# A change to a kernel

A Trainium2 kernel in raw Bass. Each change is traced through the code before it is run; then its result is given, and at the end why.

## The inputs

The reference program's inputs, by name, type and shape:

~~~text
x: float32 [4, 256, 128]
ctx_1024: float32 [4, 1601, 128]
mask_Bx1xSxS2_if1: int32 [4, 1, 256, 1601]
L0_xattn_Wqkv: float32 [384, 128]
L0_xattn_Wout: float32 [128, 128]
L0_xattn_b_out: float32 [128]
L0_xattn_Wgate: float32 [128, 128]
L0_xattn_b_gate: float32 [128]
L0_xattn_gamma: float32 [128]
L0_xattn_beta: float32 [128]
L0_ffn_weight: float32 [128, 128]
L0_ffn_aux_weight1: float32 [128, 128]
L0_ffn_aux_weight2: float32 [128, 128]
L0_ffn_bias: float32 [128]
L1_xattn_wq: float32 [128, 128]
L1_xattn_bq: float32 [128]
L1_xattn_wk: float32 [128, 128]
L1_xattn_bk: float32 [128]
L1_xattn_wv: float32 [128, 128]
L1_xattn_bv: float32 [128]
L1_xattn_wo: float32 [128, 128]
L1_xattn_bo: float32 [128]
L1_ffn_gate_W: float32 [128, 8]
L1_ffn_gate_b: float32 [8]
L1_ffn_expert_W: float32 [8, 128, 128]
L1_ffn_expert_b: float32 [8, 128]
~~~

## The kernel

This version passes the check below. Parts that the changes do not touch are left out, as marked.

~~~python
from contextlib import ExitStack, contextmanager
import concourse.bass as bass
from concourse import mybir
import numpy as np
NB, SQ, SK, D = 4, 256, 1601, 128
H, HD = 16, 8
E = 8
NT = NB * SQ
TS = 124
KT = (SK + TS - 1) // TS
LAST = SK - TS * (KT - 1)
ROWS = SK // KT
SKP = TS * KT
HG = 4
NG = H // HG
BASIS, WIN = 128, 12
TERMS = [(0, 0), (0, 1), (1, 0), (1, 1), (0, 2), (2, 0)]
# ... lines 18 to 26 left out
VC = HD + 1
# ... lines 28 to 42 left out
def stage(nc, G, carried=()):
    used = list(carried)
    def sem(name):
        used.append(nc.alloc_semaphore(name=f"{name}_again"))
        return used[-1]
    G["sem"] = sem
# ... lines 49 to 51 left out
CHUNKS = [(0, 1), (1, 5), (5, 9), (9, KT)]
NC = len(CHUNKS)
CHUNK_KEYS = [(TS * t0, min(TS * t1, SK)) for t0, t1 in CHUNKS]
LOW, HIGH = 6, 7
EPS = 1e-5
KEY_STEPS = [1 + (t1 - t0 + 1) // 2 for t0, t1 in CHUNKS]
LATE = ("wout", "wout_t", "wgate", "ffn_wt", "ffn_a1t", "ffn_a2", "L1_wq", "L1_wo")
COLUMNS = ("b_out", "b_gate", "b_ffn", "bq", "bk", "bv", "bo")
class SideBanks:
# ... lines 61 to 63 left out
    def fill(self, bank, *what):
        self.fillings[bank] += 1
        self.number[(bank, *what)] = self.fillings[bank]
        return self.fillings[bank]
# ... lines 68 to 74 stand in the diff
    if j == 0:
        first = {2: (0, 2), 8: (0, 3), 24: (1, 0), 28: (1, 1), 40: (1, 2), 46: (1, 3)}
    elif j < NB - 1:
        first = {at: (j + 1, n) for n, at in enumerate((10, 14, 20, 26) if j == 1 else (8, 12, 18, 26))}
    else:
        return None
    for at, (b, n) in first.items():
        if slot - at in KEY_OFFSETS[:key_steps(b, n)]:
# ... lines 83 to 95 stand in the diff
    return (34, 38, 42) if j == NB - 1 else (30, 34, 38) if j == NB else (26, 30, 34)
SPREAD_X_AT = ((0, 14), (0, 17))
QUERIES_AT = ((0, 15), (0, 18))
TURN_RSTD_AT = {(0, 22): 1, (1, 6): 2, (2, 6): 3}
CENTRE_X_AT = ((0, 20), (0, 34))
# ... lines 101 to 114 stand in the diff
    return range(first, first + ahead), range(first + ahead, first + ahead + after)
# ... lines 116 to 122 stand in the diff
def expert_at(j, slot):
    steps = (8, 10, 22, 24, 34, 38, 42, 46)
    return steps.index(slot) if j > NB and slot in steps else None
def main_path(nc, G):
    ps, checks = G["ps"], G["checks"]
    kst, qst, ident, ones_mean = G["k_side"], G["q_side"], G["ident"], G["ones_mean"]
    UB, NJ = KT * NG, 2 * NB
    with ExitStack() as ctx:
# ... lines 131 to 133 left out
        def sem(name):
            sems.append(nc.alloc_semaphore(name=name))
            return sems[-1]
# ... lines 137 to 140 left out
        def prob_slot(u):
            return u % 4 if u < WIDE_FROM * UB else (u - WIDE_FROM * UB) % 7
# ... lines 143 to 191 left out
        KW = max(k1 - k0 for k0, k1 in CHUNK_KEYS)
        k0_all, k1 = sb("k0", [128, 3, KW]), sb("k1", [128, 2, KW])
        ka, kb = k0_all[:, 0:2, :], k0_all[:, 2, :]
        kp0, kp1 = sb("k0_parts", [128, 2, 3, KW], BF16), sb("k1_parts", [128, 2, 3, KW], BF16)
        v1s = sb("v1", [128, 2, 4, H, VC])
        with ExitStack() as tables:
            k_table = tables.enter_context(nc.sbuf_tensor("k_table_sb", [128, 2 * SK], F32))
# ... lines 199 to 208 left out
        side = SideBanks()
        made, seen = ({bank: sem(f"side{bank}_{what}") for bank in (LOW, HIGH)} for what in ("filled", "read"))
        (x_in, xrest_in, xtok_in, xtok_rest_in, w0_in, beta_in, ident_in, wk1_in, q_tab_in, pick_in, q2_in, late_in, expert_in, r_out, r_in, rt_in, tok_all_in,
         v0_out, q0_out, q_in, k1_in, v1_in, shift_in, shift2_in, mask_in, out_sem) = (sem(n) for n in (
            "x_in", "x_rest_in", "x_tok_in", "x_tok_rest_in", "w0_in", "beta_in", "ident_in", "wk1_in", "q_tab_in", "pick_in", "q2_in", "late_in",
            "expert_in", "r_out", "r_in", "rt_in", "tok_all_in", "v0_out", "q0_out", "q_in", "k1_in", "v1_in", "shift_in", "shift2_in", "mask_in", "out_sem"))
        tok_in, ct_in = ([sem(f"{a}_in{n}") for n in range(NC)] for a in ("tok", "ct"))
        table_in = [sem(f"table_in{n}") for n in range(NC)]
        bias_in = [sem(f"bias_in{n}") for n in range(3)]
        k_in = [sem(f"k_in{n}") for n in range(NC)]
# ... lines 219 to 225 stand in the diff
            "xq_ready", "q_cosd", "q_sind", "q_full", "q_hi", "q_rest", "q_mid", "q_lo", "residual_added", "w_scaled"))
        (bn_done, aggr_done, var_done, rs_ready, cn_ready, r_spread, k0_full, hi0, rest0, mid0, lo0, rest1, mid1, lo1) = (sem(n) for n in (
            "bn_done", "aggr_done", "var_done", "rs_ready", "cn_ready", "r_spread", "k0_full", "hi0", "rest0", "mid0", "lo0",
            "rest1", "mid1", "lo1"))
        (scores_ready, probs_ready, probs_used, sums_copied, mask_seen, zeroed, den_ready, den_below, den_inside, batch_done,
         all_inside, checked) = (sem(n) for n in (
            "scores_ready", "probs_ready", "probs_used", "sums_copied", "mask_seen", "zeroed", "den_ready", "den_below", "den_inside",
            "batch_done", "all_inside", "checked"))
        (resid, post_aggr, post_var, post_normed, ffn_done, post_pow, o_diff, gated, q1_full, q1_hi, q1_rest, q1_mid, q1_lo, bz_summed,
         folds, gate_exp, gate_step, expert_sum) = (sem(n) for n in (
            "residual", "post_aggr", "post_var", "post_normed", "ffn_done", "post_pow", "o_diff", "gated", "q1_full", "q1_hi", "q1_rest",
            "q1_mid", "q1_lo", "bz_summed", "folds", "gate_exp", "gate_step", "expert_sum"))
        first_made, first_seen = sem("first_sample"), sem("first_maxima")
        (e_stats, e_aggr, e_var, gw_centred, last_made, last_scaled, last_sum, last_added, last_step, rank_step, prs_halved, comb_ready,
         comb_r_ready) = (sem(n) for n in (
            "e_stats", "e_aggr", "e_var", "gate_w_centred", "last_made", "last_scaled", "last_sum", "last_added", "last_step", "rank_step",
            "prs_halved", "comb_ready", "comb_r_ready"))
        y_done = [sem(f"y_done{t}") for t in range(TT)]
        least_ready, lowest_ready = sem("least_ready"), sem("lowest_ready")
        QL = 16 * len(TERMS)
# ... lines 246 to 268 left out
        def late_chunk(b, n):
            return NC * (b - LATE_FROM) + n
# ... lines 271 to 281 left out
        def tensor_program(pe):
# ... lines 283 to 304 left out
            def spread_rstd(bank, n):
                for t in range(*CHUNKS[n]):
                    r = rows_of(t)
                    at = TS * (t - CHUNKS[n][0])
# ... lines 309 to 342 left out
            def keys(b, n, k):
                (t0, t1), (k_0, k_1) = CHUNKS[n], CHUNK_KEYS[n]
                w = k_1 - k_0
                if k == 0:
                    pe.wait_ge(cn_ready, NC * b + n + 1)
# ... lines 348 to 371 left out
            def second_layer_keys(b, n, what):
                k_0, k_1 = CHUNK_KEYS[n]
                pe.wait_ge(ct_late_in, 16 * (b - LATE_FROM + 1))
                if "k1" in what:
                    fill(HIGH, "k1", b, n)
                    pe.matmul(ps[:, HIGH, 0:k_1 - k_0], wk1[:], ct[:, k_0:k_1], start=True, stop=True).then_inc(made[HIGH], 1)
                if "v1" in what:
                    fill(LOW, "v1", b, n)
                    one_layer_values(LOW, n, 1).then_inc(made[LOW], 1)
            def sample(j, c):
                if c == 0:
                    pe.wait_ge(q_in, QL * (j + 1))
                    if j < NB:
                        pe.wait_ge(k_in[0], QL * (j + 1))
                    else:
                        pe.wait_ge(k1_in, QL * (j - NB + 1))
# ... lines 388 to 412 left out
            def scores(u):
                j, t, g = u // UB, u % UB // NG, u % NG
                bias, n = j < NB, [t0 for t0, _ in CHUNKS].index(t) if t in [t0 for t0, _ in CHUNKS] else None
                width = rows_of(t)
                at = slice(TS * t, TS * t + width)
                if u >= 2:
                    pe.wait_ge(probs_ready, u - 1)
                if u % UB == 0:
# ... lines 421 to 428 stand in the diff
                    if t:
                        pe.wait_ge(far_k_in[(0, 1, 5).index(t)], 32)
                if bias and g == 0 and t % 2 == 0 and t:
                    pe.wait_ge(far_q_in[query_slot(j, run)], far_queries(j, run))
                    if run == 1:
                        pe.wait_ge(q2_in, QL * (j + 1))
                        pe.wait_ge(shift2_in, 32 * (j + 1))
                banks = (2 * (u % 2), 2 * (u % 2) + 1)
                for i in range(2):
                    for half, bank in enumerate(banks):
                        rows = slice(HALF * half, HALF * half + HALF)
                        last = pe.matmul(ps[0:width, bank, SQ * i:SQ * (i + 1)], kst[rows, j % 2, 2 * g + i, at],
                                         qst[rows, query_slot(j, run), 2 * g + i, :], start=i == 0, stop=True, skip_group_check=True)
                if bias:
                    for half, bank in enumerate(banks):
                        rows = slice(HALF * half, HALF * half + HALF)
                        last = pe.matmul(ps[0:width, bank, :].rearrange("p (i n) -> p i n", n=SQ)[:, :, first_near(run):first_near(run) + NEAR],
                                         G["bias_w"][rows, at], near[rows, t:t + 1, :].broadcast_to((HALF, 2, NEAR)),
                                         start=False, stop=True, skip_group_check=True)
                last.then_inc(scores_ready, 1)
            def values(u):
                j, t, g = u // UB, u % UB // NG, u % NG
# ... lines 451 to 458 left out
                if j >= NB and t == 0 and g == 0:
                    pe.wait_ge(v1_in, 16 * (j - NB + 1))
# ... lines 461 to 466 left out
                last.then_inc(probs_used, 1)
# ... lines 468 to 647 left out
            for u in range(0, NJ * UB, 2):
                j, pair = u // UB, u % UB // 2
# ... lines 650 to 678 left out
        def sync_program(sp):
# ... lines 680 to 685 left out
            def store_rstd(b):
                sp.wait_ge(rs_ready, b + NC)
                sp.dma_start(G["r_dram"][b].rearrange("(p t) -> p t", t=KT), rs_row[:]).then_inc(r_out, 16)
            def load_rstd(b):
                sp.wait_ge(r_out, 16 * b)
                sp.wait_ge(made[LOW], side.of(LOW, "k0", b - 1, NC - 1))
                sp.dma_start(cn[:], G["r_dram"][b:b + 1, 0:SK].broadcast_to((128, SK))).then_inc(r_in, 16)
# ... lines 693 to 697 left out
            def place_keys(b, n, which=(0, 1, 2)):
                c, s = NC * b + n, n % 2
                k_0, k_1 = CHUNK_KEYS[n]
                if n == 0 and b > 1:
                    sp.wait_ge(scores_ready, UB * (b - 1))
# ... lines 703 to 707 left out
            def load_queries_of(j):
# ... lines 709 to 712 left out
                if j > 1:
                    sp.wait_ge(scores_ready, UB * (j - 1))
                    sp.wait_ge(q_in, QL * j)
                place_queries(j, 0, q_in)
            def load_second_copy(j):
                sp.wait_ge(q2_in, QL * j)
                place_queries(j, 1, q2_in)
                place_far(j, 1)
                place_shift(j, 1, shift2_in)
            def place_queries(j, run, done):
                for r, (part, _) in enumerate(TERMS):
                    sp.dma_start(qst[r::HD, query_slot(j, run), :, :], qp[:, part, columns(j % NB)]).then_inc(done, 16)
            def place_far(j, run):
                slot, which = query_slot(j, run), run if j < NB else len(RUNS)
                if run > 1:
                    sp.wait_ge(scores_ready, UB * j + NG * RUNS[run - 2][1])
                for rows, part in ((slice(FAR[0], 128, HD), G["far_q"][which, 0]),
                                   (slice(FAR[1], MAIN_SHIFT_ROW, HD), G["far_q"][which, 1, 0:HD - 1]),
                                   (slice(HALF + FAR[1], HALF + MAIN_SHIFT_ROW, HD), G["far_q"][which, 1, HD:2 * HD - 1])):
                    sp.dma_start(qst[rows, slot, :, :], part.unsqueeze(1).broadcast_to((part.shape[0], H8, SQ))).then_inc(far_q_in[slot], 16)
            def load_second_keys(j, terms):
                b = j - NB
                if b == 0:
                    for s in range(2):
                        sp.wait_ge(k1_out[s], 16 * LATE_FROM * NC // 2)
# ... lines 738 to 752 stand in the diff
                if m >= 2:
                    sp.wait_ge(k1_late_out[s], 16 * (m // 2))
                    sp.wait_ge(v1_late_out[s], 16 * (m // 2))
                sp.wait_ge(seen[LOW], side.of(LOW, "v1", b, n))
                sp.dma_start(G["v_dram"][1, b, :, t0:t1], v1s[:, s, 0:t1 - t0]).then_inc(v1_late_out[s], 16)
                sp.wait_ge(lo1, NC * b + n + 1)
                sp.dma_start(G["k_dram"][1, b, :, :, k_0:k_1], kp1[:, s, :, 0:k_1 - k_0]).then_inc(k1_late_out[s], 16)
            def load_second_values(j):
                b = j - NB
                if b == 0:
# ... lines 763 to 771 stand in the diff
                sp.dma_start(v[:, j % 2], G["v_dram"][1, b]).then_inc(v1_in, 16)
            def load_shift(j):
                sp.wait_ge(seen[LOW], side.of(LOW, "maxima", j))
# ... lines 775 to 779 left out
            def store_output(b):
                if b:
                    sp.wait_ge(out_sem, 16 * TT * b)
                for t in range(TT):
                    sp.wait_ge(seen[LOW], side.of(LOW, "expert", b, t))
                    at = b * SQ + 128 * t
                    sp.dma_start(G["out"][at:at + 128], y[:, b % 2, t, :]).then_inc(out_sem, 16)
            def load_tables(n):
                k_0, k_1 = CHUNK_KEYS[n]
# ... lines 789 to 830 left out
            place_far(0, 6)
# ... lines 832 to 839 left out
            for j in range(1, NB - 1):
                place_far(j, 2)
                load_queries_of(j + 1)
                place_far(j + 1, 0)
                place_keys(j + 1, 0)
                place_far(j, 3)
                place_keys(j + 1, 1)
                place_far(j, 4)
                if j + 2 < NB:
                    store_rstd(j + 2)
                place_keys(j + 1, 2)
# ... lines 851 to 860 stand in the diff
                if j == NB - 1:
                    place_far(j, 2)
                    load_second_keys(j + 1, range(0, 3))
                    load_queries_of(j + 1)
                    place_far(j + 1, 0)
                    place_far(j, 3)
                    load_second_keys(j + 1, range(3, 5))
                    place_far(j, 4)
                    load_second_keys(j + 1, range(5, 6))
                    place_far(j, 5)
                    load_second_values(j + 1)
                    place_far(j, 6)
                else:
# ... lines 874 to 896 stand in the diff
            for s in range(2):
                sp.wait_ge(k0_out[s], 16 * NB * NC // 2)
            redo_of["SP"] = read_redo(sp)
        def stored(sp):
            sp.wait_ge(out_sem, 16 * TT * (NB - 1))
        def store_last(sp):
            stored(sp)
            for t in range(TT):
                at = (NB - 1) * SQ + 128 * t
                sp.wait_ge(y_done[t], 1)
                sp.dma_start(G["out"][at:at + 128], y[:, (NB - 1) % 2, t, :]).then_inc(out_sem, 16)
            sp.wait_ge(out_sem, 16 * TT * NB)
        def gpsimd_program(pool):
            def look_at_mask(i):
                if i:
                    pool.wait_ge(mask_seen, i)
                b, (c, k_0, k_1) = i // 4, MASK_PIECES[i % 4]
                pool.dma_start(mask_q[:, 0:k_1 - k_0], G["mask"][b, 128 * c:128 * c + 128, k_0:k_1]).then_inc(mask_in, 16)
            def norm_context(b, n):
                k_0, k_1 = CHUNK_KEYS[n]
# ... lines 917 to 919 left out
            def power_of(t0, t1):
                pool.wait_ge(var_done, 1 + CHUNKS.index((t0, t1)))
                pool.tensor_tensor(rs[0:TS, 0, t0:t1], rs[0:TS, 0, t0:t1], power[0:TS, t0:t1], ALU.pow).then_inc(rs_ready, 1)
            def power_of_rows(b):
                pool.wait_ge(var_done, b + NC)
# ... lines 925 to 929 left out
            def parts(b, n):
                c, s = NC * b + n, n % 2
                w = CHUNK_KEYS[n][1] - CHUNK_KEYS[n][0]
                if b < LATE_FROM:
                    pool.wait_ge(seen[HIGH], side.of(HIGH, "k1", b, n))
                    pool.tensor_tensor(k1[:, s, 0:w], k1[:, s, 0:w], kp1[:, s, 0, 0:w], ALU.subtract).then_inc(rest1, 1)
# ... lines 936 to 939 left out
                if b < LATE_FROM:
                    pool.wait_ge(mid1, c + 1)
                    pool.tensor_tensor(kp1[:, s, 2, 0:w], k1[:, s, 0:w], kp1[:, s, 1, 0:w], ALU.subtract).then_inc(lo1, 1)
                pool.wait_ge(mid0, c + 1)
                pool.tensor_tensor(kp0[:, s, 2, 0:w], ka[:, s, 0:w], kp0[:, s, 1, 0:w], ALU.subtract).then_inc(lo0, 1)
            def store_keys(b, n, which="kv"):
# ... lines 946 to 950 left out
                if "v" in which:
                    bank = last_values(b, n)
                    pool.wait_ge(seen[bank], side.of(bank, "v", b, n))
                    if b < LATE_FROM:
                        pool.dma_start(G["v_dram"][1, b, :, t0:t1], v1s[:, s, 0:t1 - t0]).then_inc(v1_out[s], 16)
# ... lines 956 to 958 left out
                if n == NC - 1:
                    pool.dma_start(G["v_dram"][0, b], v[:, b % 2]).then_inc(v0_out, 16)
# ... lines 961 to 996 left out
            def second_parts(n):
                w = CHUNK_KEYS[n][1] - CHUNK_KEYS[n][0]
                pool.wait_ge(seen[HIGH], side.of(HIGH, "k1", 0, n))
                pool.tensor_tensor(k1[:, n, 0:w], k1[:, n, 0:w], kp1[:, n, 0, 0:w], ALU.subtract).then_inc(rest1, 1)
# ... lines 1001 to 1003 left out
                pool.tensor_tensor(kp1[:, n, 2, 0:w], k1[:, n, 0:w], kp1[:, n, 1, 0:w], ALU.subtract).then_inc(lo1, 1)
# ... lines 1005 to 1029 left out
            for b in range(1, NB):
                for n in range(NC):
                    norm_context(b, n)
                for n in range(NC):
                    parts(b, n)
                    store_keys(b, n)
                    if b == 2 and n == 0:
                        look_at_mask(0)
# ... lines 1038 to 1044 left out
                if b > 1:
                    look_at_mask(b - 1)
# ... lines 1047 to 1049 left out
            for j in range(NB - 1, NJ - 1):
# ... lines 1051 to 1054 left out
                else:
                    post_power(2 * NB + j - NB - 1)
                for looks in looks_of(j):
                    for i in looks:
                        if i + 1 < 4 * NB:
                            look_at_mask(i + 1)
            post_power(3 * NB - 2)
            post_power(3 * NB - 1)
            rank_last()
            redo_of["POOL"] = read_redo(pool)
        def scalar_program(act):
            def exp(u):
                rows = rows_of(u % UB // NG)
                act.wait_ge(scores_ready, u + 1)
                if u == WIDE_FROM * UB + 4:
                    act.wait_ge(lo0, NB * NC)
                if taken_ahead(u):
                    act.wait_ge(probs_used, taken_ahead(u))
# ... lines 1073 to 1075 left out
            def gate(b, k):
# ... lines 1077 to 1079 left out
                elif k == 2:
# ... lines 1081 to 1085 left out
            def second_keys(b, n):
# ... lines 1087 to 1093 left out
                act.wait_ge(made[HIGH], side.of(HIGH, "k1", b, n))
                act.activation(k1[:, s, 0:w], ps[:, HIGH, 0:w], ACT.Identity, bias=col["bk"])
                act.activation(kp1[:, s, 0, 0:w], ps[:, HIGH, 0:w], ACT.Identity, bias=col["bk"]).then_inc(seen[HIGH], 1)
            def middle_of_second(b, n):
# ... lines 1098 to 1100 left out
                act.activation(kp1[:, s, 1, 0:w], k1[:, s, 0:w], ACT.Copy).then_inc(mid1, 1)
# ... lines 1102 to 1122 left out
            def load_table(n):
                k_0, k_1 = CHUNK_KEYS[n]
# ... lines 1125 to 1128 left out
            def load_turned(b):
                bank = last_values(b - 1, NC - 1)
                act.wait_ge(made[bank], side.of(bank, "v", b - 1, NC - 1))
# ... lines 1132 to 1142 stand in the diff
                    act.dma_start(xtok[:, 2:XT, :], G["x_tok"][:, 2:XT, :]).then_inc(xtok_rest_in, 16)
                elif (j, i) == (0, 2):
                    load_table(3)
                elif (j, i) == (0, 3):
                    act.dma_start(x[:, SQ:NT], G["x_t"][:, SQ:NT]).then_inc(xrest_in, 16)
                elif (j, i) == (0, 4):
# ... lines 1149 to 1151 left out
                elif (j, i) == (0, 6):
                    load_token_rows(1)
                elif (j, i) == (0, 16):
                    load_turned(1)
                elif (j, i) == (0, 11):
                    place_far_keys(act, 1, 3)
                elif (j, i) == (0, 30):
                    act.dma_start(late_all[:], G["late"]).then_inc(late_in, 16)
                elif (j, i) == (0, 22):
                    load_token_rows(2)
                elif (j, i) in ((1, 2), (1, 36)):
# ... lines 1163 to 1170 stand in the diff
            act.dma_start(wvg_columns[:], G["wvg_columns"]).then_inc(beta_in, 16)
            act.dma_start(w0c[:, 4:6, :], G["wv_wk"]).then_inc(wk1_in, 16)
            act.preload_act_table(ACT.Exp)
# ... lines 1174 to 1177 left out
            act.dma_start(tok[:, CHUNKS[2][0]:KT, :].rearrange("p t d -> p (t d)"), G["ctx_first"][:, D * CHUNKS[2][0]:]).then_inc(tok_in[2], 16)
            act.dma_start(ct[:, CHUNK_KEYS[2][0]:SK], G["ctx_t"][0, :, CHUNK_KEYS[2][0]:SK]).then_inc(ct_in[2], 16)
# ... lines 1180 to 1212 left out
            act.wait_ge(probs_used, UB * NJ)
            act.wait_ge(made[HIGH], side.of(HIGH, "pick", NJ - 2))
# ... lines 1215 to 1232 left out
        def vector_program(dve):
# ... lines 1234 to 1337 left out
            def rotate_keys(b, n):
# ... lines 1339 to 1349 left out
                for to in range(0, 128, 32):
                    at = to ^ 32
# ... lines 1352 to 1354 left out
            def high_part(b, n):
# ... lines 1356 to 1358 left out
                dve.wait_ge(k_in[n2], QL * (b2 + 1))
# ... lines 1360 to 1367 left out
            def both_values(b, n, k):
                c, s = NC * b + n, n % 2
                t0, t1 = CHUNKS[n]
                if k == 0:
# ... lines 1372 to 1377 left out
                    if n == 0 and b > 1:
                        dve.wait_ge(probs_used, UB * (b - 1))
# ... lines 1380 to 1386 left out
                for p0, p1 in pieces:
                    r, nt = rows_of(p1 - 1), p1 - p0
                    at = 2 * D * (p0 - a0)
# ... lines 1390 to 1394 left out
            def first_layer_values(b, n):
                t0, t1 = CHUNKS[n]
                if n == 0:
                    dve.wait_ge(probs_used, UB * (b - 1))
                    dve.wait_ge(v0_out, 16 * (b - 1))
                dve.wait_ge(made[HIGH], side.of(HIGH, "v", b, n))
                for p0, p1 in ((t0, t1),) if t1 < KT else ((t0, KT - 1), (KT - 1, KT)):
                    r, nt = rows_of(p1 - 1), p1 - p0
                    at = D * (p0 - t0)
# ... lines 1404 to 1407 left out
            def second_layer_values(b, n):
                m, s = late_chunk(b, n), n % 2
                t0, t1 = CHUNKS[n]
                if m < 2:
                    dve.wait_ge(v1_out[s], 16 * LATE_FROM * NC // 2)
                else:
                    dve.wait_ge(v1_late_out[s], 16 * (m // 2))
                dve.wait_ge(made[LOW], side.of(LOW, "v1", b, n))
                for p0, p1 in ((t0, t1),) if t1 < KT else ((t0, KT - 1), (KT - 1, KT)):
                    r, nt = rows_of(p1 - 1), p1 - p0
                    at = D * (p0 - t0)
                    product = ps[0:r, LOW, at:at + D * nt].rearrange("p (t h d) -> p t h d", h=H, d=HD)
                    last = dve.tensor_copy(v1s[0:r, s, p0 - t0:p1 - t0, :, 0:HD], product)
                last.then_inc(seen[LOW], 1)
            def second_layer_keys(b, n):
                m, s = late_chunk(b, n), n % 2
                w = CHUNK_KEYS[n][1] - CHUNK_KEYS[n][0]
                if m < 2:
                    dve.wait_ge(k1_out[s], 16 * LATE_FROM * NC // 2)
                else:
                    dve.wait_ge(k1_late_out[s], 16 * (m // 2))
                    dve.wait_ge(lo1, NC * b + n - 1)
                dve.wait_ge(made[HIGH], side.of(HIGH, "k1", b, n))
                dve.tensor_scalar(k1[:, s, 0:w], ps[:, HIGH, 0:w], col["bk"], None, ALU.add)
                dve.tensor_scalar(kp1[:, s, 0, 0:w], ps[:, HIGH, 0:w], col["bk"], None, ALU.add).then_inc(seen[HIGH], 1)
            def second_layer_parts(b, n):
                c, s = NC * b + n, n % 2
                w = CHUNK_KEYS[n][1] - CHUNK_KEYS[n][0]
                dve.wait_ge(seen[HIGH], side.of(HIGH, "k1", b, n))
                dve.tensor_tensor(k1[:, s, 0:w], k1[:, s, 0:w], kp1[:, s, 0, 0:w], ALU.subtract).then_inc(rest1, 1)
                dve.wait_ge(rest1, c + 1)
                dve.tensor_copy(kp1[:, s, 1, 0:w], k1[:, s, 0:w]).then_inc(mid1, 1)
                dve.wait_ge(mid1, c + 1)
                dve.tensor_tensor(kp1[:, s, 2, 0:w], k1[:, s, 0:w], kp1[:, s, 1, 0:w], ALU.subtract).then_inc(lo1, 1)
            def keys(b, n):
# ... lines 1443 to 1454 left out
            def look_at_mask(i):
                _, k_0, k_1 = MASK_PIECES[i % 4]
                dve.wait_ge(mask_in, 16 * (i + 1))
                at = 2 * NB + i
                dve.tensor_reduce(checks[:, at:at + 1], mask_q[:, 0:k_1 - k_0], AX.X, ALU.min, apply_absolute_value=True)\
                   .then_inc(mask_seen, 1)
# ... lines 1461 to 1474 left out
            def copy_sums(j):
                if j:
                    dve.wait_ge(made[HIGH], side.of(HIGH, "pick", j - 1))
                for n in range(2 if j < NJ - 1 else 1):
                    dve.wait_ge(probs_used, UB * (j + 1) - 2 + 2 * n)
# ... lines 1480 to 1523 left out
            def post_norm(b, k, what):
# ... lines 1525 to 1535 left out
                dve.wait_ge(made[HIGH], side.of(HIGH, what, b))
# ... lines 1537 to 1539 left out
                dve.wait_ge(seen[HIGH], side.of(HIGH, what, b))
# ... lines 1541 to 1567 left out
            def query_high(b):
# ... lines 1569 to 1571 left out
                dve.wait_ge(q_in, QL * (b + 1))
                dve.wait_ge(q2_in, QL * (b + 1))
# ... lines 1574 to 1597 left out
            def centre_experts():
                dve.wait_ge(made[LOW], side.of(LOW, "gate_w"))
                dve.tensor_copy(gw[:], ps[:, LOW, 0:E]).then_inc(seen[LOW], 1)
                for i, bank in enumerate((HIGH, LOW)):
                    dve.wait_ge(made[bank], side.of(bank, "expert_w", i))
                    dve.tensor_copy(ew[:, 4 * i:4 * i + 4, :].rearrange("p e d -> p (e d)"), ps[:, bank, :]).then_inc(seen[bank], 1)
                for i, bank in enumerate((HIGH, LOW)):
                    dve.wait_ge(seen[bank], side.of(bank, "expert_w", i))
                dve.sem_inc(gw_centred, 1)
# ... lines 1607 to 1613 stand in the diff
                dve.wait_ge(post_pow, 2 * NB + b + 1)
                for t in range(TT):
                    last = dve.scalar_tensor_tensor(out=es[:, t, :], in0=ps[:, LOW, E * t:E * t + E], scalar=prs[:, t:t + 1], in1=gbias[:],
# ... lines 1617 to 1624 left out
                if later:
                    second_layer_keys(*later)
                    second_layer_values(*later)
# ... lines 1628 to 1749 left out
            def least_of_checks():
                dve.wait_ge(checked, NJ)
# ... lines 1752 to 1825 left out
            for j in range(1, NB - 1):
# ... lines 1827 to 1849 left out
                for i in looks_of(j)[1]:
                    look_at_mask(i)
# ... lines 1852 to 1854 left out
            for j in range(NB - 1, NJ):
# ... lines 1856 to 1859 left out
                looks = [i for part in looks_of(j) for i in part]
                if looks:
                    look_at_mask(looks[0])
# ... lines 1863 to 1866 left out
                else:
                    project(j - NB - 1)
                    token_norm(j - NB - 1)
# ... lines 1870 to 1908 stand in the diff
            token_norm(NB - 1)
            check_finite(NJ - 1)
            least_of_checks()
# ... lines 1912 to 1923 left out
def load_keys(eng, G, layer, b, slot, done, terms=range(len(TERMS)), keys=(0, SK)):
    kd = G["k_dram"][layer, b].rearrange("(i h) s k -> i s h k", h=H8)
    for n in terms:
        eng.dma_start(G["k_side"][n::HD, slot, :, keys[0]:keys[1]], kd[:, TERMS[n][1], :, keys[0]:keys[1]]).then_inc(done, 16)
def layer_norm_x(nc, G, tag, src, dst):
    ps, ones_mean = G["ps"], G["ones_mean"]
    HALF, PER = NT // 2, NT // 256
    with ExitStack() as ctx:
        sq = ctx.enter_context(nc.sbuf_tensor(f"ln_sq_{tag}", [128, NT], F32))
        rstd = ctx.enter_context(nc.sbuf_tensor(f"ln_rstd_{tag}", [128, 2 * PER], F32))
        sems = [G["sem"](f"{n}_{tag}") for n in
# ... lines 1935 to 1978 left out
def reload(nc, G, x, loads):
    with stage(nc, G):
        loaded, filled = G["sem"]("reloaded"), G["sem"]("refilled")
# ... lines 1982 to 2003 left out
def queries_again(nc, G, xn):
    ps = G["ps"]
    with ExitStack() as ctx:
        q = ctx.enter_context(nc.sbuf_tensor("q_full_redo", [128, NT], F32))
        qp = ctx.enter_context(nc.sbuf_tensor("q_parts_redo", [128, 3, NT], BF16))
        q_ready, q_full, hi, rest, mid, lo, stored = (G["sem"](n) for n in (
# ... lines 2010 to 2020 left out
        def _(pe):
            for n in range(2):
                pe.matmul(ps[:, n, :], G["later"]["wq"], xn[:, half(n)], start=True, stop=True).then_inc(q_ready, 1)
# ... lines 2024 to 2033 left out
                dve.tensor_scalar(q[:, half(n)], ps[:, n, :], G["later"]["bq"], float(np.float32(1.0 / np.sqrt(HD))),
                                  ALU.add, ALU.mult).then_inc(q_full, 1)
# ... lines 2036 to 2041 left out
def attention_full_maximum(nc, G, layer, att):
    ps = G["ps"]
    bias = layer == 0
    with ExitStack() as ctx:
        def sb(name, shape, dt=F32):
            return ctx.enter_context(nc.sbuf_tensor(f"{name}_redo{layer}", shape, dt))
        def sem(name):
            return G["sem"](f"{name}_redo_{layer}")
# ... lines 2050 to 2059 left out
        (k_in, q_in, v_in, v_tile, zero_rows, max_ready, max_done, max_turned, shift_hi, shift_ready,
         shift_in, scores_ready, probs_ready, probs_masked, probs_used, acc_ready, acc_copied, picked, den_ready,
         batch_done, init, v_slot_free, sides_ready, scratch_free) = (sem(n) for n in (
# ... lines 2063 to 2065 left out
        if not bias:
# ... lines 2067 to 2074 left out
            one_ready, vsum_turned, vsum_ready = sem("one_ready"), sem("vsum_turned"), sem("vsum_ready")
            ones_mean = G["ones_mean"]
            mask_in, mask_ready, any_ready, none_ready, neg_ready, neg_done, any_turned, any_bc, num_ready, den_fixed, num_fixed = (
                sem(n) for n in ("mask_in", "mask_ready", "any_ready", "none_ready", "neg_ready", "neg_done",
# ... lines 2079 to 2083 left out
        def _(sp):
            sp.wait_ge(init, n_init)
            def batch(b, prefetch):
# ... lines 2087 to 2092 left out
                sp.dma_start(v[:, 0:KT - 1], G["v_dram"][layer, b][:, 0:KT - 1]).then_inc(v_in, 16)
                sp.dma_start(v[0:LAST, KT - 1], G["v_dram"][layer, b][0:LAST, KT - 1]).then_inc(v_in, 16)
                if not bias:
# ... lines 2096 to 2098 left out
                    sp.dma_start(mk[0:LAST, KT - 1, :], G["mask_t"][b][SK - LAST:SK]).then_inc(mask_in, 16)
# ... lines 2100 to 2113 left out
        def _(pool):
# ... lines 2115 to 2117 left out
            with pool.Fori(0, NB) as b:
                with pool.Fori(0, KT // 2) as i:
                    for s in range(2):
                        pool.wait_ge(v_in, 32 * (b + 1))
                        pool.wait_ge(probs_used, NG * KT * b + NG)
                        pool.wait_ge(probs_used, NG * (KT * b + 2 * i + s) + 1)
# ... lines 2124 to 2342 left out
            G["sem"](n) for n in
# ... lines 2344 to 2388 left out
        prod, hidden0, hidden1, tanh_done = (G["sem"](n) for n in ("prod", "hidden0", "hidden1", "tanh"))
# ... lines 2390 to 2420 left out
        v_full, prod = (G["sem"](n) for n in ("v_full", "o1_ps"))
# ... lines 2422 to 2436 left out
def experts(nc, G, x, xn, ew):
    ps = G["ps"]
    TT = NT // 128
    with ExitStack() as ctx:
        def sb(name, shape, dt=F32):
            return ctx.enter_context(nc.sbuf_tensor(f"{name}_again", shape, dt))
        def sem(name):
            return G["sem"](name)
# ... lines 2445 to 2638 left out
def shape_constants():
# ... lines 2640 to 2647 left out
    def resize(n):
        at = (np.arange(n) + 0.5) * BASIS / n - 0.5
# ... lines 2650 to 2660 left out
    for t in range(KT):
        k0, k1 = TS * t, min(TS * t + TS, SK)
# ... lines 2663 to 2681 left out
    for run, (t0, t1) in enumerate(RUNS):
# ... lines 2683 to 2685 left out
        n0 = first_near(run)
        side = np.where(q < n0, -1.0, np.where(q >= n0 + NEAR, 1.0, 0.0))
# ... lines 2688 to 2719 left out
    half = HD // 2
# ... lines 2721 to 2740 left out
    side, group = side_order(), group_order()
# ... lines 2742 to 2767 left out
def kernel(**inputs):
# ... lines 2769 to 2773 left out
    G = {k: nc.dram_tensor(f"in_{k}", a.shape, mybir.dt.from_np(a.dtype), kind="ExternalInput").ap()
         for k, a in arrays.items()}
    for k in ("bias_q", "bias_k", "near_q", "far_q", "far_k"):
        G[k] = G[k].bitcast(BF16)
# ... lines 2778 to 2780 left out
    G["v_dram"] = nc.dram_tensor("v_scratch", (2, NB, 128, KT, H, VC), F32).ap()
# ... lines 2782 to 2785 left out
~~~

## The check

Each version is built for the chip and then run in the instruction-level simulator with its race detector on. The run must end, and the outputs must be finite and agree with the reference within bounds. A version can fail by a data race, a semaphore race, a deadlock, NaN or inf, wrong values, a read of memory that it has not written, or a refusal by the build. The simulator fills memory that was never written with NaN and refuses most reads of bytes that still belong to an earlier tile.

## Change 1, to the kernel above

~~~diff
--- before.py
+++ after.py
@@ -68,7 +68,9 @@
     def of(self, bank, *what):
         return self.number[(bank, *what)]
 KEY_OFFSETS = (0, 3, 5)
-LATE_FROM = 2
+LATE_FROM = 3
+LATE_CHUNKS = {NB + 1: (2, 3)}
+LATE_LOADS = ((3, 0, NC),)
 def key_steps(b, n):
     return KEY_STEPS[n] if b < LATE_FROM else 2
 def keys_at(j, slot):
@@ -83,13 +85,16 @@
             return b, n, KEY_OFFSETS.index(slot - at)
     return None
 def second_keys_at(j, slot):
-    chunks = {NB: {32: (4, "k1v1"), 36: (5, "k1"), 40: (5, "v1"), 48: (6, "k1"), 50: (6, "v1")},
-              NB + 1: {14: (3, "k1"), 16: (3, "v1"), 28: (4, "k1v1"), 32: (5, "k1"), 36: (5, "v1"), 48: (6, "k1"), 50: (6, "v1")},
-              NB + 2: {14: (3, "k1"), 16: (3, "v1")}}
-    if slot not in chunks.get(j, {}):
+    if j == NB:
+        steps = {32: (0, "k1v1"), 36: (1, "k1"), 40: (1, "v1")}
+    elif j in LATE_CHUNKS:
+        steps = {at: (LATE_CHUNKS[j][i // 2], ("k1", "v1")[i % 2]) for i, at in enumerate((14, 16, 28, 32, 40, 44)) if i // 2 < len(LATE_CHUNKS[j])}
+    else:
+        steps = {}
+    if slot not in steps:
         return None
-    m, what = chunks[j][slot]
-    return *divmod((j - NB + 1) * NC + m, NC), what
+    m, what = steps[slot]
+    return *divmod(NC * LATE_FROM + m, NC), what
 def sample_at(j):
     if j < NB - 1:
         return (33, 35, 37) if j else (35, 37, 39)
@@ -101,14 +106,13 @@
 FOLD_AT = ((1, 7), (1, 8), (1, 9))
 WIDE_FROM = NB - 1
 VALUES_AT = {NB - 1: (2, 0, 3, 3, 0, 3, 3, 0, 3, 1, 3, 0, 3, 1, 3, 3, 3, 1, 3, 1, 3, 2, 2, 2, 2, 2),
-             NB: (2, 0, 3, 3, 0, 3, 3, 0, 3, 1, 3, 0, 3, 1, 3, 2, 2, 2, 2, 2, 1, 1, 3, 2, 3, 4),
-             NB + 1: (2, 0, 3, 3, 1, 0, 3, 2, 1, 3, 3, 2, 2, 2, 2, 2, 1, 1, 1, 2, 3, 2, 3, 2, 2, 4),
-             NB + 2: (2, 0, 3, 3, 1, 0, 3, 2, 1, 3, 3, 2, 3, 1, 3, 1, 3, 0, 3, 1, 3, 1, 3, 1, 3, 3)}
+             NB: (2, 0, 3, 3, 1, 3, 2, 1, 3, 2, 2, 1, 3, 2, 2, 2, 2, 2, 1, 2, 1, 1, 3, 1, 3, 4),
+             NB + 1: (2, 0, 3, 3, 1, 1, 3, 1, 1, 3, 3, 2, 2, 2, 2, 2, 1, 1, 3, 1, 3, 1, 3, 1, 3, 4)}
 def values_at(j, pair):
     if j < WIDE_FROM:
         return 2
-    return VALUES_AT.get(j, (2, 0, 3, 3, 1, 0, 3, 3, 3, 2, 2, 1, 3, 1, 3, 1, 3, 0, 3, 1, 3, 1, 3, 1, 3, 3))[pair]
-LOOKS = {1: (0, 1), 2: (0, 1), NB - 1: (1, 2), NB: (1, 3), NB + 1: (1, 3), NB + 2: (1, 2)}
+    return VALUES_AT.get(j, (2, 0, 3, 3, 1, 0, 3, 3, 3, 2, 2, 2, 2, 1, 3, 1, 3, 0, 3, 1, 3, 1, 3, 1, 3, 3))[pair]
+LOOKS = {1: (0, 1), 2: (0, 1), NB - 1: (1, 2), NB: (1, 2), NB + 1: (1, 2), NB + 2: (1, 2), NB + 3: (1, 1)}
 def looks_of(j):
     first = sum(sum(LOOKS[i]) for i in LOOKS if i < j)
     ahead, after = LOOKS.get(j, (0, 0))
@@ -116,7 +120,7 @@
 def gate_at(j, slot):
     if not 1 <= j <= NB:
         return None
-    steps = (38, 40, 43, 45, 48) if j < NB - 1 else (8, 14, 18, 22, 26)
+    steps = (38, 40, 43, 46, 49) if j < NB - 1 else (8, 14, 18, 22, 26)
     return steps.index(slot) if slot in steps else None
 CENTRE_EXPERTS_AT = ((NB, 42), (NB, 46))
 SCALED_LAST = (0, 1, 4, 5, 2, 3, 6, 7)
@@ -219,7 +223,7 @@
         far_k_in, far_q_in = ([sem(f"far_{a}_in{n}") for n in range(4)] for a in "kq")
         k0_out, k1_out, v1_out, k1_late_out, v1_late_out = ([sem(f"{a}_out{s}") for s in range(2)]
                                                             for a in ("k0", "k1", "v1", "k1_late", "v1_late"))
-        ct_late_in, k1_rest_in = sem("ct_late_in"), sem("k1_rest_in")
+        ct_late_in = sem("ct_late_in")
         (ones_set, power_set, stats_set, values_set, x_stats, x_aggr, x_var, x_pow, spread, qa_ps, qa_scaled, xq_ready, rot_a, rot_b,
          q_full, q_hi, q_rest, q_mid, q_lo, plus, w_scaled) = (sem(n) for n in (
             "ones_set", "power_set", "stats_set", "values_set", "x_stats", "x_aggr", "x_var", "x_pow", "x_spread", "qa_ps", "qa_scaled",
@@ -421,8 +425,6 @@
                     pe.wait_ge(shift_in, 32 * (j + 1))
                 if bias and n and g == 0:
                     pe.wait_ge(k_in[n], QL * (j + 1))
-                if j >= NB + LATE_FROM and (t, g) == (CHUNKS[3][0], 0):
-                    pe.wait_ge(k1_rest_in, QL * (j - NB - LATE_FROM + 1))
                 run = t // 2
                 if u < UB and g == 0 and t in (0, 1, 5):
                     pe.wait_ge(bias_in[(0, 1, 5).index(t)], 32)
@@ -738,15 +740,21 @@
                 else:
                     sp.wait_ge(k1_in, QL * b)
                 load_keys(sp, G, 1, b, j % 2, k1_in, terms)
-            def load_late_keys(j, half):
-                b = j - NB
-                sp.wait_ge(k1_in, QL * (b + half))
-                if half and b > LATE_FROM:
-                    sp.wait_ge(k1_rest_in, QL * (b - LATE_FROM))
-                for s in range(2):
-                    sp.wait_ge(k1_late_out[s], 16 * (2 * (b - LATE_FROM) + max(half, 1 - s) + 1))
-                cut = CHUNK_KEYS[3][0]
-                load_keys(sp, G, 1, b, j % 2, (k1_in, k1_rest_in)[half], keys=((0, cut), (cut, SK))[half])
+            def load_late_keys(i):
+                b, n0, n1 = LATE_LOADS[i]
+                sp.wait_ge(k1_in, QL * b)
+                for n in range(n0, n1):
+                    m = late_chunk(b, n)
+                    sp.wait_ge(k1_late_out[m % 2], 16 * (m // 2 + 1))
+                load_keys(sp, G, 1, b, (NB + b) % 2, k1_in, keys=(CHUNK_KEYS[n0][0], CHUNK_KEYS[n1 - 1][1]))
+            def load_late_values(b, n0, n1):
+                for n in range(n0, n1):
+                    m = late_chunk(b, n)
+                    sp.wait_ge(v1_late_out[m % 2], 16 * (m // 2 + 1))
+                sp.wait_ge(probs_used, UB * (NB + b - 1))
+                sp.wait_ge(v1_in, 16 * b)
+                t0, t1 = CHUNKS[n0][0], CHUNKS[n1 - 1][1]
+                sp.dma_start(v[:, b % 2, t0:t1], G["v_dram"][1, b, :, t0:t1]).then_inc(v1_in, 16)
             def store_late(b, n):
                 m, s = late_chunk(b, n), n % 2
                 (t0, t1), (k_0, k_1) = CHUNKS[n], CHUNK_KEYS[n]
@@ -763,9 +771,6 @@
                     for s in range(2):
                         sp.wait_ge(v1_out[s], 16 * LATE_FROM * NC // 2)
                     sp.wait_ge(v0_out, 16 * NB)
-                if b >= LATE_FROM:
-                    for s in range(2):
-                        sp.wait_ge(v1_late_out[s], 16 * 2 * (b - LATE_FROM + 1))
                 sp.wait_ge(probs_used, UB * (j - 1))
                 if b:
                     sp.wait_ge(v1_in, 16 * b)
@@ -851,10 +856,10 @@
                 if j + 2 < NB:
                     load_rstd_tiles(j + 2)
                 place_far(j, 5)
+                place_far(j, 6)
                 place_keys(j + 1, 3)
                 if j + 2 < NB:
                     load_rstd(j + 2)
-                place_far(j, 6)
                 load_shift(j + 1)
                 load_second_copy(j + 1)
             for j in range(NB - 1, NJ - 1):
@@ -874,23 +879,20 @@
                     load_queries_of(j + 1)
                     if j == NB:
                         place_far(j + 1, 0)
-                    if j == NB:
+                    if j + 1 < NJ - 1:
                         load_second_keys(j + 1, range(len(TERMS)))
+                        load_second_values(j + 1)
+                        store_late(3, 2 * (j - NB))
                     else:
-                        store_late(j - NB + 1, 2)
-                        load_late_keys(j + 1, 0)
-                        store_late(j - NB + 1, 3)
-                        load_late_keys(j + 1, 1)
-                    load_second_values(j + 1)
-                    if j < NJ - 2:
-                        store_late(j - NB + 2, 0)
+                        load_late_keys(0)
+                        load_late_values(3, 0, NC)
                 if j == NB - 1:
                     for dst, src in ((ew, G["expert_w"]), (gw, G["gate_w"]), (gbias, G["gate_b"].broadcast_to((128, E))),
                                      (eb, G["expert_b"]), (lower, G["lower_index"])):
                         sp.dma_start(dst[:], src).then_inc(expert_in, 16)
                 load_shift(j + 1)
                 if NB <= j < NJ - 2:
-                    store_late(j - NB + 2, 1)
+                    store_late(3, 2 * (j - NB) + 1)
                 if j > NB:
                     store_output(j - NB - 1)
             store_output(NB - 2)
@@ -1132,11 +1134,7 @@
                 for n, (k_0, k_1) in ((0, (0, CHUNK_KEYS[1][1])), (2, (CHUNK_KEYS[2][0], SK))):
                     act.dma_start(ct[:, k_0:k_1], G["ctx_t"][b, :, k_0:k_1]).then_inc(ct_in[n], 16)
             def load_turned_again(b):
-                if b > LATE_FROM:
-                    act.wait_ge(made[HIGH], side.of(HIGH, "k1", b - 1, NC - 1))
-                    act.wait_ge(made[LOW], side.of(LOW, "v1", b - 1, NC - 1))
-                else:
-                    act.wait_ge(made[HIGH], side.of(HIGH, "v", NB - 1, NC - 1))
+                act.wait_ge(made[HIGH], side.of(HIGH, "v", NB - 1, NC - 1))
                 act.dma_start(ct[:], G["ctx_t"][b]).then_inc(ct_late_in, 16)
             def load_bulk(j, i):
                 if (j, i) == (0, 1):
@@ -1163,8 +1161,8 @@
                     load_turned(2 if i == 2 else 3)
                 elif (j, i) == (1, 15):
                     load_token_rows(3)
-                elif (j, i) in ((NB - 1, 12), (NB + 1, 19)):
-                    load_turned_again(LATE_FROM + (j > NB))
+                elif (j, i) in ((NB - 1, 46),):
+                    load_turned_again(LATE_FROM)
             act.dma_start(w0_gb, G["w0_gb"]).then_inc(w0_in, 16)
             act.dma_start(G["centre_ident"][:], G["centre_ident_in"]).then_inc(ident_in, 16)
             act.dma_start(q_table[:], G["q_table"]).then_inc(q_tab_in, 16)
@@ -1607,7 +1605,7 @@
             def choose(b):
                 def bc(a, shape):
                     return a.broadcast_to(shape)
-                later = (b + LATE_FROM, NC - 1) if b + LATE_FROM < NB else None
+                later = divmod(NC * LATE_FROM + LATE_CHUNKS[NB + b + 1][0], NC) if NB + b + 1 in LATE_CHUNKS else None
                 first = GATE_STEPS * b
                 S3, S4 = (128, TT, E), (128, TT, E, E)
                 dve.wait_ge(made[LOW], side.of(LOW, "gate", b))
@@ -1870,39 +1868,45 @@
                     choose(j - NB - 1)
                     copy_factors(j - NB - 1)
                     add_bias(j - NB - 1)
-                    if j < NJ - 1:
-                        second_layer_parts(j - NB + 1, 3)
-                if looks:
+                    if j in LATE_CHUNKS:
+                        second_layer_parts(*divmod(NC * LATE_FROM + LATE_CHUNKS[j][0], NC))
+                if j == NJ - 1:
                     look_at_mask(looks[1])
-                later = j - NB + 2 if NB <= j < NJ - 2 else None
+                later = [divmod(NC * LATE_FROM + m, NC) for m in LATE_CHUNKS.get(j, ())]
                 if j < NJ - 1:
                     sample_maxima(j + 1, 0)
-                    if later:
-                        second_layer_keys(later, 0)
-                        second_layer_values(later, 0)
-                        second_layer_parts(later, 0)
+                    if j == NB:
+                        second_layer_keys(LATE_FROM, 0)
+                        second_layer_values(LATE_FROM, 0)
+                        second_layer_parts(LATE_FROM, 0)
+                    elif later:
+                        second_layer_keys(*later[1])
                     sample_maxima(j + 1, 1)
-                    if later:
-                        second_layer_keys(later, 1)
+                    if j == NB:
+                        second_layer_keys(LATE_FROM, 1)
+                    elif later:
+                        second_layer_values(*later[1])
                     make_shift(j + 1)
-                    if later:
-                        second_layer_values(later, 1)
-                        second_layer_parts(later, 1)
-                    look_at_mask(looks[2])
+                    if j == NB:
+                        second_layer_values(LATE_FROM, 1)
+                        second_layer_parts(LATE_FROM, 1)
+                    elif later:
+                        second_layer_parts(*later[1])
+                    look_at_mask(looks[1])
                 if j == NB:
                     centre_experts()
                 if j > NB:
                     weigh(j - NB - 1, 0)
-                if len(looks) > 3:
-                    look_at_mask(looks[3])
+                if later[2:]:
+                    second_layer_keys(*later[2])
+                    second_layer_values(*later[2])
                 if j > NB:
                     weigh(j - NB - 1, 1)
-                if later:
-                    second_layer_keys(later, 2)
-                    second_layer_values(later, 2)
                 copy_sums(j)
-                if later:
-                    second_layer_parts(later, 2)
+                if later[2:]:
+                    second_layer_parts(*later[2])
+                if j < NJ - 1:
+                    look_at_mask(looks[2])
             take_sums(NJ - 1)
             check_range(NJ - 1)
             project(NB - 1)
~~~

### Trace

1. The diff in order.
   - `LATE_FROM` goes from 2 to 3. `LATE_CHUNKS = {5: (2, 3)}` and `LATE_LOADS = ((3, 0, 4),)` are new.
   - `second_keys_at` gets new slots for the PE fillings of LOW and HIGH.
   - `VALUES_AT` is redistributed over pairs. `LOOKS` is redistributed and gains an entry for j = 7.
   - `gate_at` moves 45 to 46 and 48 to 49.
   - `k1_rest_in` and its PE wait go away.
   - SP: `load_late_keys` is rewritten, `load_late_values` is new, and the late wait leaves `load_second_values`. `place_far(j, 6)` now precedes `place_keys(j + 1, 3)`. The calls for j ≥ 4 are rearranged.
   - ACT: `load_turned_again` loses its branch and is issued at (3, 46).
   - DVE: `choose` derives `later` from `LATE_CHUNKS`. The order of late work and mask looks in the j loop is rewritten.
   - No hunk touches the `gpsimd_program` text.

2. Constants. KT = 13, UB = 52, NJ = 8, NC = 4, QL = 96. `late_chunk(3, n)` = n, so m runs 0 to 3. `16 * LATE_FROM * NC // 2` = 96, which is six stores per parity for twelve early chunks. `key_steps(2, n)` is now 2, 3, 3, 3. At j = 1 the starts 10, 14, 20, 26 give slots 10, 13; 14, 17, 19; 20, 23, 25; 26, 29, 31. None collides, and sample slots begin at 33.

3. PE side fillings against DVE draining. At j = 4 the slots are sample 30, k1v1(3,0) 32, sample 34, k1(3,1) 36, sample 38, v1(3,1) 40. DVE does maxima 0, keys and values (3,0), maxima 1, keys (3,1), `make_shift`, values (3,1). The orders agree. At j = 5, `choose(0)` takes `divmod(12 + 2, 4)` = (3, 2) for slots 14 and 16. Then come sample 26, k1(3,3) 28, sample 30, v1(3,3) 32, sample 34, and DVE follows with `later[1]` = (3, 3) in the same order. The comprehension stops at index 3 because `LATE_CHUNKS[5]` has two entries, so slots 40 and 44 are not used and `later[2:]` is empty.

4. Does the reuse of `k1` and `kp1` slots hold? For m = 2 DVE waits `k1_late_out[0]` ≥ 16 and `lo1` ≥ 13. Pool gives 12 increments of `lo1` and `second_layer_parts(3, 0)` the thirteenth. For m = 3 the waits are `k1_late_out[1]` ≥ 16 and `lo1` ≥ 14. SP issues `store_late(3, 0)` and `store_late(3, 1)` at its j = 4, before DVE needs the slots at j = 5. At SP's j = 5 follow `store_late(3, 2)` and `store_late(3, 3)`, each after its own `lo1` and `seen[LOW]` waits. Ordered.

5. `load_late_keys(0)` runs at SP's j = 6. It waits `k1_in` ≥ 288 and `k1_late_out` up to 32 on both parities, then loads keys 0 to 1601 into slot 7 % 2 = 1. Could PE still read slot 1 for j = 5? `load_queries_of(7)` comes just before it and contains `sp.wait_ge(scores_ready, UB * (j - 1))` = 312, the end of j = 5. The six DMAs bring `k1_in` to 384, which is what `sample(7, 0)` waits for. With all keys on `k1_in`, removing the `k1_rest_in` wait leaves no reader uncovered.

6. `load_late_values(3, 0, 4)` waits `v1_late_out` ≥ 32 on both parities, `probs_used` ≥ 312 and `v1_in` ≥ 48, then writes `v[:, 1, 0:13]`. `values` for j = 7 waits `v1_in` ≥ 64. The DMA semaphore reaches 64 only when all its bytes have landed, since the Trainium skill's DMA page says only the full 16 means that. The wait dropped from `load_second_values` concerned b ≥ LATE_FROM, and that function is now called only for b = 0, 1, 2.

7. `place_far(j, 6)` waits `scores_ready` ≥ 52j + 4·10, progress that depends on run 5 and not on `place_keys(j + 1, 3)`. It feeds t = 12 of the same j, so the move to an earlier place makes no cycle.

8. `LOOKS` as a count. The sums are 1, 1, 3, 3, 3, 3, 2 = 16. The ranges are j = 1: 0; j = 2: 1; j = 3: 2–4; j = 4: 5–7; j = 5: 8–10; j = 6: 11–13; j = 7: 14, 15. DVE's calls `looks[0]`, `looks[1]`, `looks[2]` for j = 3 to 6 and `looks[0]`, `looks[1]` for j = 7 cover all sixteen with legal indices.

9. Does Pool issue the sixteen mask loads those looks wait for? Pool issues `look_at_mask(0)` at b = 2, then `look_at_mask(b - 1)` gives 1 and 2. After that `for j in range(NB - 1, NJ - 1)` is j = 3, 4, 5, 6, with `if i + 1 < 4 * NB: look_at_mask(i + 1)` for each i of `looks_of(j)`.
   - j = 3: i = 2, 3, 4 issues 3, 4, 5.
   - j = 4: issues 6, 7, 8.
   - j = 5: issues 9, 10, 11.
   - j = 6: i = 11, 12, 13 issues 12, 13, 14.
   
   Piece 15 would come from i = 14, which now belongs to `looks_of(7)`, and Pool's loop never reaches j = 7. After the loop stand `post_power`, `post_power`, `rank_last` and `read_redo`.

10. Could an omitted Pool line supply piece 15? Under the old `LOOKS` the j = 6 range was 13, 14, 15, so the printed lines issued 14 and 15 there, and 0 to 15 exactly once in all. A hidden extra issue would have been a seventeenth load. The omitted stretch in the j loop sits ahead of an `else: post_power(...)`, and no hunk alters Pool, so the old text stands.

11. Consequence on DVE at j = 7. `look_at_mask(14)` waits `mask_in` ≥ 240, which fifteen loads of 16 reach. Then `if j == NJ - 1: look_at_mask(looks[1])` runs `dve.wait_ge(mask_in, 16 * (i + 1))` with i = 15, which is 256. `mask_in` stays at 240. DVE never reaches `copy_sums(7)`, `project(3)` or the last output, so SP's wait on `y_done` cannot pass either.

12. Remaining places. The ACT load at (3, 46) waits for the last `v` filling of batch 3, and the PE waits `ct_late_in` ≥ 16 before slot 32 of j = 4. The gate shift to 46 and 49 stays within 52 slots. The three new `VALUES_AT` rows and the default row still have 26 entries. Their hidden consumers are not judged.

13. Weighing. The late key and value path closes on its waits in the printed lines. The mask schedule does not: sixteen looks are awaited and fifteen pieces are loaded, on every schedule, independent of timing. The forecast is that the run gets into the last attention pass and then stops with DVE waiting on `mask_in` for ever.

Verdict before the run: it deadlocks (chance of passing: 4 in 100).

### Result

The version deadlocked.

~~~text
DeadlockException: Deadlock detected!
simulate(): machine quiescent with 48 timeline(s) still parked — deadlock:
  core 0 I-5559: parked on SemWait { wait: SyncWait { sync_type: semaphore, id: 103, ant_name: Some("side7_read"), wait_mode: sem_ge_imm, wait_value: Some(86), wait_reg: None }, receive_overhead_ns: 29 }
  core 0 I-6231: parked on SemWait { wait: SyncWait { sync_type: semaphore, id: 102, ant_name: Some("side6_read"), wait_mode: sem_ge_imm, wait_value: Some(102), wait_reg: None }, receive_overhead_ns: 0 }
  core 0 I-6614: parked on SemWait { wait: SyncWait { sync_type: semaphore, id: 237, ant_name: Some("e_var"), wait_mode: sem_ge_imm, wait_value: Some(4), wait_reg: None }, receive_overhead_ns: 35 }
~~~

## Trying a fix

Steps 9 and 11 found it: piece 15 is never loaded. The shown waits on `side7_read` 86, `side6_read` 102 and `e_var` 4 likely follow from the stopped DVE; the 48-entry list is cut before any `mask_in` wait. Pool must issue piece 15 before its final `post_power`.

~~~diff
--- before.py
+++ after.py
@@ -1062,4 +1062,5 @@
                             look_at_mask(i + 1)
             post_power(3 * NB - 2)
+            look_at_mask(4 * NB - 1)
             post_power(3 * NB - 1)
             rank_last()
~~~

`look_at_mask(15)` waits for `mask_seen` 15, which DVE's look at piece 14 gives early in j = 7, so `mask_q` is free. The load brings `mask_in` to 256 before Pool blocks on the last token norm, so no cycle arises. Sixteen loads meet sixteen looks. The risk is a second fault in the tail, which the failed run never reached, or a left-out reuse of `mask_q`; the printed late path otherwise closes. Chance of passing: 86 in 100.

The patched version passed the check.

The run confirms that piece 15 was the missing load and that the tail behind it passes; the patched version was not run on a chip. The patch cures the fault: the sixteenth look gets its piece, and the one wait it brings, `mask_seen` at 15, guards `mask_q`. It gives up no part of the change. That the three shown waits follow from the stopped DVE rests on left-out lines, as "likely" says; the pass fits it.

## Why change 1 failed

The rule comes from the code: on a semaphore that is only incremented, as `mask_in` is here, a wait above the final count never passes, so a chip would hang too (not run). Before the change the `LOOKS` table protected these lines by ending at `NB + 2`, which is also the last trip of Pool's loop, so every look from DVE had its load. The new entry `NB + 3` belongs to a trip that DVE makes and Pool does not.

The trace in hindsight. The forecast was right, and steps 9 and 11 decided it. Step 7 is false in "progress that depends on run 5": the wait reads `RUNS[run - 2]` with run 6, which is run 4. Its figure "4·10" rests on `RUNS`, which is left out. Step 8 is false in "cover all sixteen": the calls it names for j = 3 to 7 make fourteen looks, and pieces 0 and 1 are looked at by DVE's `for i in looks_of(j)[1]` at j = 1 and 2; the total of sixteen stands. Step 12 is false in "The three new `VALUES_AT` rows": two rows are new, NB and NB + 1; the NB − 1 row is unchanged and NB + 2 is removed. Step 10 inferred the unseen Pool lines from the old counts; the pass of the patched version supports that. In the simulator that pass also bears out the late keys, the late values and the moved `place_far`.

To carry over. When a table that both a loading and a waiting engine walk is changed, run both loops to their last trip and compare the semaphore's final count with the largest wait.
